# A change to a kernel

A Trainium2 kernel in Tile for eight cores. Each change is traced through the code before it is run; then its result is given, and at the end why.

## The inputs

From the reference program:

~~~python
kernel_name = 'mk_prb_d1_jaxref_r8_ec47f4'
_drawn_inputs = setup_float32
def setup_float32(seed: int=0):
    np.random.seed(seed)
    _w = jnp.asarray
    def _L0_attn_setup():
        import jax, jax.numpy as jnp
        import numpy as np
        import math
        N_HEADS = 16
        def _rope_cache(seq_len, head_dim, dtype):
            half = head_dim // 2
            inv_freq = 1.0 / 10000.0 ** (jnp.arange(half, dtype=jnp.float32) / half)
            t = jnp.arange(seq_len, dtype=jnp.float32)
            freqs = jnp.einsum('t,f->tf', t, inv_freq)
            cos = jnp.repeat(jnp.cos(freqs), 2, axis=-1).astype(dtype)
            sin = jnp.repeat(jnp.sin(freqs), 2, axis=-1).astype(dtype)
            return (cos, sin)
        def _rotate_half(x):
            x1 = x[..., ::2]
            x2 = x[..., 1::2]
            return jnp.stack((-x2, x1), axis=-1).reshape(x.shape)
        key = jax.random.key(0)
        ks = jax.random.split(key, 5)
        B, T, D = (2, 256, 256)
        s = 1.0 / math.sqrt(D)
        return {'x': jax.random.normal(ks[0], (B, T, D), dtype=jnp.float32), 'Wq': jax.random.normal(ks[1], (D, D), dtype=jnp.float32) * s, 'Wk': jax.random.normal(ks[2], (D, D), dtype=jnp.float32) * s, 'Wv': jax.random.normal(ks[3], (D, D), dtype=jnp.float32) * s, 'Wo': jax.random.normal(ks[4], (D, D), dtype=jnp.float32) * s}
    _L0_attn_in = _L0_attn_setup()
    def _L0_ffn_setup():
        import jax, jax.numpy as jnp
        import numpy as np
        BF16 = jnp.bfloat16
        E4M3 = jnp.float8_e4m3fn
        FEATURES = 256
        HIDDEN = 1024
        B, S = (4, 256)
        def _qdot(x, w, out_dtype=BF16):
            return jnp.dot(x.astype(E4M3), w.astype(E4M3), preferred_element_type=out_dtype)
        key = jax.random.key(0)
        k1, k2, k3 = jax.random.split(key, 3)
        x = jax.random.normal(k1, (B, S, FEATURES), dtype=BF16)
        w_gating = jax.random.normal(k2, (2, FEATURES, HIDDEN), dtype=jnp.float32) / np.sqrt(FEATURES)
        w_linear = jax.random.normal(k3, (HIDDEN, FEATURES), dtype=jnp.float32) / np.sqrt(HIDDEN)
        return {'x': x, 'w_gating': w_gating, 'w_linear': w_linear}
    _L0_ffn_in = _L0_ffn_setup()
    _d = {'L0_attn_x': _L0_attn_in['x'], 'L0_attn_Wq': _L0_attn_in['Wq'], 'L0_attn_Wk': _L0_attn_in['Wk'], 'L0_attn_Wv': _L0_attn_in['Wv'], 'L0_attn_Wo': _L0_attn_in['Wo'], 'L0_ffn_w_gating': _L0_ffn_in['w_gating'], 'L0_ffn_w_linear': _L0_ffn_in['w_linear']}
    _x0 = _d['L0_attn_x']
    _d['L0_attn_x'] = jax.random.normal(jax.random.fold_in(jax.random.key(0), 1), (4, 512, 256), dtype=_x0.dtype)
    del _x0
    return _d
def setup_float32(seed=0):
    import zlib
    import numpy as np
    out = dict(_drawn_inputs(seed))
    spreads = {}
    factors = {}
    for name, (base, spread) in spreads.items():
        noise = np.random.default_rng([zlib.crc32(name.encode()), seed]).standard_normal(out[name].shape)
        drawn = base * np.exp(spread * noise) if base else spread * noise
        out[name] = jnp.asarray(drawn.astype(out[name].dtype))
    for name, factor in factors.items():
        out[name] = (out[name] * factor).astype(out[name].dtype)
    return out
def setup_inputs():
    return {k: jnp.asarray(v).astype(jnp.bfloat16) for k, v in setup_float32(0).items()}
~~~

## The kernel

This version passes the check below.

~~~python
import numpy as np
from concourse import mybir
from concourse.libnrt import CoreAddress, get_dma_mask_from_physical
from concourse.replica_groups import logical_to_physical_core_id
BF = mybir.dt.bfloat16
F16 = mybir.dt.float16
F32 = mybir.dt.float32
U16 = mybir.dt.uint16
ALU = mybir.AluOpType
ACT = mybir.ActivationFunctionType
MAGIC = 1.5 * 2.0 ** 30
EPS = 1e-5
SQ = 2.0 ** -8
def input_shard_spec():
    return {
        "L0_attn_x": (("core_a", "core_b"), None, None),
        "L0_attn_Wq": ("hbm", None),
        "L0_attn_Wk": ("hbm", None),
        "L0_attn_Wv": ("hbm", None),
        "L0_attn_Wo": (None, "hbm"),
        "L0_ffn_w_gating": (None, None, "hbm"),
        "L0_ffn_w_linear": ("hbm", None),
    }
def route(arm, rank):
    tgt = logical_to_physical_core_id(arm.logical - arm.logical % 8 + rank, arm.node_id_4)
    pc = CoreAddress.from_physical(tgt)
    return dict(pid=pc.pnc, routing_id=pc.rid, dma_engine_mask=get_dma_mask_from_physical(int(arm) % 128, tgt))
def consts():
    perm = np.zeros((128, 256), np.float32)
    for h in range(8):
        for j in range(16):
            perm[16 * h + j, 32 * h + j] = 1.0
        for i in range(8):
            perm[16 * h + 2 * i + 1, 32 * h + 16 + 2 * i] = -1.0
            perm[16 * h + 2 * i, 32 * h + 16 + 2 * i + 1] = 1.0
    ident = np.eye(128, dtype=np.float32)
    fold = np.zeros((128, 128), np.float32)
    for a in range(4):
        for s in range(32):
            for r in range(32):
                if s % 16 == r % 16:
                    fold[32 * a + s, 32 * a + r] = 1.0
    inv = 1.0 / 10000.0 ** (np.arange(8, dtype=np.float32) / 8)
    fr = np.arange(512, dtype=np.float32)[None, :] * inv[:, None]
    cos = np.repeat(np.cos(fr), 2, axis=0)
    sin = np.repeat(np.sin(fr), 2, axis=0)
    table = np.tile(np.concatenate([cos, sin], axis=0), (4, 1))
    return np.concatenate([ident, perm, fold, table], axis=1).astype(np.float16)
def kernel(tc, ins, outs):
    nc = tc.nc
    x, out = ins["L0_attn_x"], outs[0]
    wq, wk, wv, wo = (ins["L0_attn_" + n] for n in ("Wq", "Wk", "Wv", "Wo"))
    wg, wl = ins["L0_ffn_w_gating"], ins["L0_ffn_w_linear"]
    cdram = nc.inline_tensor(consts())
    with tc.sbuf_pool(name="sbuf", bufs=1) as sb, tc.psum_pool(name="ps", bufs=1) as ps:
        big = lambda n: ps.tile([128, 2, 512], F32, name=n, tag="big", bufs=3)
        acc = lambda n: ps.tile([128, 512], F32, name=n, tag="acc", bufs=2)
        xt = [sb.tile([128, 256], BF, name=f"x{t}") for t in range(4)]
        cst = sb.tile([128, 1024], F16, name="cst")
        wk_s, wq_s, wv_s = (sb.tile([128, 256], BF, name=n) for n in ("wk_s", "wq_s", "wv_s"))
        wo_s = sb.tile([128, 2, 128], BF, name="wo_s")
        wg_s = sb.tile([128, 2, 2, 512], BF, name="wg_s")
        wl_s = sb.tile([128, 4, 256], BF, name="wl_s")
        for t in range(4):
            nc.sync.dma_start(out=xt[t][:], in_=x[0, t * 128:(t + 1) * 128, :])
        nc.scalar.dma_start(out=cst[:, 0:512], in_=cdram[:, 0:512])
        nc.scalar.dma_start(out=wk_s[:], in_=wk[:, :])
        nc.scalar.dma_start(out=wq_s[:], in_=wq[:, :])
        nc.sync.dma_start(out=cst[:, 512:1024], in_=cdram[:, 512:1024])
        nc.sync.dma_start(out=wv_s[:], in_=wv[:, :])
        nc.sync.dma_start(out=wg_s[:, 0], in_=wg[0].rearrange("(c p) n -> p c n", p=128))
        nc.sync.dma_start(out=wg_s[:, 1], in_=wg[1].rearrange("(c p) n -> p c n", p=128))
        nc.sync.dma_start(out=wl_s[:], in_=wl[:, :].rearrange("(c p) d -> p c d", p=128))
        nc.sync.dma_start(out=wo_s[:], in_=wo[:, :].rearrange("(c p) k -> p c k", p=128))
        ident, perm, fold, table = cst[:, 0:128], cst[:, 128:384], cst[:, 384:512], cst[:, 512:1024]
        epst = sb.tile([128, 1], F32, name="epst")
        nc.gpsimd.memset(epst[:], EPS)
        ones = sb.tile([128, 32], BF, name="ones")
        nc.gpsimd.memset(ones[:], 1.0)
        vp = sb.tile([128, 4, 8, 32], BF, name="vp")
        nc.gpsimd.memset(vp[:, :, :, 16:32], 0.0)
        wop = sb.tile([128, 2, 8, 32], BF, name="wop")
        nc.gpsimd.memset(wop[:, :, :, 16:32], 0.0)
        st = sb.tile([128, 4, 6], F32, name="st")
        mv = sb.tile([128, 4, 2], F32, name="mv")
        lnv = sb.tile([128, 4], F32, name="lnv")
        rstd = sb.tile([128, 4], F32, name="rstd")
        xnT = sb.tile([128, 2, 512], F16, name="xnT")
        xqT = sb.tile([128, 2, 512], F16, name="xqT")
        xn = [sb.tile([128, 256], F16, name=f"xn{t}") for t in range(4)]
        for t2 in range(2):
            for t in (2 * t2, 2 * t2 + 1):
                nc.vector.bn_stats(out=st[:, t, :], in_=xt[t][:])
                nc.vector.bn_aggr(out=mv[:, t, :], in_=st[:, t, :])
            s2 = slice(2 * t2, 2 * t2 + 2)
            nc.scalar.activation(out=lnv[:, s2], in_=mv[:, s2, 1], func=ACT.Ln, bias=epst[:], scale=1.0)
            nc.scalar.activation(out=rstd[:, s2], in_=lnv[:, s2], func=ACT.Exp, scale=-0.5)
            for t in (2 * t2, 2 * t2 + 1):
                nc.vector.tensor_scalar(out=xn[t][:], in0=xt[t][:], scalar1=mv[:, t, 0:1], scalar2=rstd[:, t:t + 1],
                                        op0=ALU.subtract, op1=ALU.mult)
                tp = ps.tile([128, 2, 128], F16, name="tp", tag="acc", bufs=2)
                for c in range(2):
                    nc.tensor.transpose(tp[:, c, :], xn[t][:, c * 128:(c + 1) * 128], ident)
                nc.scalar.copy(out=xnT[:, :, t * 128:(t + 1) * 128], in_=tp[:])
        for t2 in range(2):
            s = slice(256 * t2, 256 * t2 + 256)
            nc.vector.tensor_scalar(out=xqT[:, :, s], in0=xnT[:, :, s], scalar1=SQ, scalar2=None, op0=ALU.mult)
            nc.vector.tensor_scalar(out=xqT[:, :, s].bitcast(U16), in0=xqT[:, :, s].bitcast(U16), scalar1=MAGIC, scalar2=MAGIC,
                                    op0=ALU.add, op1=ALU.subtract)
        wT = {}
        for n, w_s in (("k", wk_s), ("q", wq_s)):
            p = acc("w" + n)
            for c in range(2):
                nc.tensor.matmul(p[:, c * 256:(c + 1) * 256], w_s[:, c * 128:(c + 1) * 128], perm, start=True, stop=True)
            wT[n] = sb.tile([128, 512], BF, name="wT" + n)
            nc.vector.tensor_copy(out=wT[n][:], in_=p[:])
        p = acc("wvp")
        for c in range(2):
            nc.tensor.matmul(p[:, c * 128:(c + 1) * 128], wv_s[:, c * 128:(c + 1) * 128], ident, start=True, stop=True)
        wvT = sb.tile([128, 256], BF, name="wvT")
        nc.vector.tensor_copy(out=wvT[:], in_=p[:, 0:256])
        kp = sb.tile([128, 2, 512], BF, name="kp")
        kf = sb.tile([128, 2, 512], BF, name="kf")
        qp = sb.tile([128, 2, 512], BF, name="qp")
        def proj(n, dst):
            p = big("pr" + n)
            for g in range(2):
                for c in range(2):
                    nc.tensor.matmul(p[:, g, :], wT[n][:, c * 256 + g * 128:c * 256 + (g + 1) * 128], xnT[:, c, :], start=c == 0, stop=c == 1)
                nc.vector.tensor_tensor(out=dst[:, g, :], in0=p[:, g, :], in1=table, op=ALU.mult)
        proj("k", kp)
        p = big("fk")
        for g in range(2):
            nc.tensor.matmul(p[:, g, :], fold, kp[:, g, :], start=True, stop=True)
            nc.scalar.copy(out=kf[:, g, :], in_=p[:, g, :])
        proj("q", qp)
        p = acc("pv")
        for kb in range(4):
            for c in range(2):
                nc.tensor.matmul(p[:, kb * 128:(kb + 1) * 128], xnT[:, c, kb * 128:(kb + 1) * 128], wvT[:, c * 128:(c + 1) * 128], start=c == 0, stop=c == 1)
        nc.vector.tensor_copy(out=vp[:, :, :, 0:16], in_=p[:].rearrange("p (k h d) -> p k h d", k=4, h=8))
        wgq = sb.tile([128, 2, 2, 512], F16, name="wgq")
        wlq = sb.tile([128, 4, 256], F16, name="wlq")
        for u in range(2):
            nc.gpsimd.tensor_scalar(out=wgq[:, u], in0=wg_s[:, u], scalar1=SQ, scalar2=None, op0=ALU.mult)
            nc.vector.tensor_scalar(out=wgq[:, u].bitcast(U16), in0=wgq[:, u].bitcast(U16), scalar1=MAGIC, scalar2=MAGIC, op0=ALU.add, op1=ALU.subtract)
        nc.gpsimd.tensor_scalar(out=wlq[:], in0=wl_s[:], scalar1=SQ, scalar2=None, op0=ALU.mult)
        nc.vector.tensor_scalar(out=wlq[:].bitcast(U16), in0=wlq[:].bitcast(U16), scalar1=MAGIC, scalar2=MAGIC, op0=ALU.add, op1=ALU.subtract)
        hx = [sb.tile([128, 256], BF, name=f"hx{t}") for t in range(4)]
        for t in range(4):
            nc.gpsimd.tensor_scalar(out=hx[t][:], in0=xt[t][:], scalar1=0.5, scalar2=None, op0=ALU.mult)
        nc.gpsimd.tensor_copy(out=wop[:, :, :, 0:16], in_=wo_s[:].rearrange("p c (h j) -> p c h j", h=8))
        p = acc("wop")
        for g in range(2):
            for c in range(2):
                nc.tensor.matmul(p[:, g * 256 + c * 128:g * 256 + (c + 1) * 128], wop[:, c, 4 * g:4 * g + 4, :].rearrange("p h j -> p (h j)"), ident, start=True, stop=True)
        woT = sb.tile([128, 2, 256], BF, name="woT")
        nc.vector.tensor_scalar(out=woT[:].rearrange("p g d -> p (g d)"), in0=p[:], scalar1=2.0 ** -16, scalar2=None, op0=ALU.mult)
        attn = [sb.tile([128, 512], BF, name=f"attn{g}") for g in range(2)]
        for g in range(2):
            o_ps, l_ps = acc(f"o{g}"), acc(f"l{g}")
            for pr in range(2):
                for ch, blocks in enumerate((((0, 0),), ((1, 0), (3, 384)), ((2, 0),))):
                    width = sum(512 - 128 * kb for kb, _ in blocks)
                    s_ps = big("s")
                    pt = sb.tile([128, 2, 512], BF, name="pt", tag="pt", bufs=6)
                    for kb, off in blocks:
                        n = 512 - 128 * kb
                        for i in range(2):
                            a = 2 * pr + i
                            nc.tensor.matmul(s_ps[:, i, off:off + n], kf[32 * a:32 * a + 32, g, kb * 128:(kb + 1) * 128],
                                             qp[32 * a:32 * a + 32, g, kb * 128:512], start=True, stop=True, tile_position=(32 * a, 0))
                    nc.scalar.activation(out=pt[:, :, 0:width], in_=s_ps[:, :, 0:width], func=ACT.Exp, scale=0.25)
                    for kb, off in blocks:
                        nc.gpsimd.affine_select(out=pt[:, :, off:off + 128], in_=pt[:, :, off:off + 128], pattern=[[0, 2], [1, 128]],
                                                compare_op=ALU.is_ge, fill=0.0, base=0, channel_multiplier=-1)
                    for kb, off in blocks:
                        n = 512 - 128 * kb
                        for i in range(2):
                            a = 2 * pr + i
                            for dst, w in ((o_ps, vp[:, kb, 4 * g + a, :]), (l_ps, ones[:])):
                                nc.tensor.matmul(dst[32 * a:32 * a + 32, kb * 128:512], w, pt[:, i, off:off + n], start=kb == 0, stop=kb == 2,
                                                 skip_group_check=True, tile_position=(0, 32 * a))
            rl = sb.tile([128, 512], F32, name="rl", tag="rl", bufs=2)
            nc.vector.reciprocal(out=rl[:], in_=l_ps[:])
            nc.vector.tensor_tensor(out=attn[g][:], in0=o_ps[:], in1=rl[:], op=ALU.mult)
        act = sb.tile([128, 4, 512], F16, name="act")
        for i in range(4):
            p = big("ff")
            for u in range(2):
                for c in range(2):
                    nc.tensor.matmul(p[:, u, :], wgq[:, u, c, i * 128:(i + 1) * 128], xqT[:, c, :], start=c == 0, stop=c == 1)
            gt = sb.tile([128, 512], BF, name="gt", tag="gt", bufs=2)
            nc.scalar.activation(out=gt[:], in_=p[:, 0, :], func=ACT.Gelu_apprx_tanh, scale=65536.0)
            nc.vector.scalar_tensor_tensor(out=act[:, i, :], in0=p[:, 1, :], scalar=256.0, in1=gt[:], op0=ALU.mult, op1=ALU.mult)
            nc.vector.tensor_scalar(out=act[:, i, :].bitcast(U16), in0=act[:, i, :].bitcast(U16), scalar1=MAGIC, scalar2=MAGIC, op0=ALU.add, op1=ALU.subtract)
        mine = [sb.tile([128, 256], BF, name=f"mine{t}") for t in range(4)]
        every = [sb.tile([128, 4, 2, 256], BF, name=f"every{t}") for t in range(4)]
        fin = [sb.tile([128, 4, 256], BF, name=f"fin{t}") for t in range(4)]
        for t in range(4):
            p = acc("fo")
            s = slice(t * 128, (t + 1) * 128)
            for g in range(2):
                nc.tensor.matmul(p[:, 0:256], attn[g][:, s], woT[:, g, :], start=g == 0, stop=False)
            for i in range(4):
                nc.tensor.matmul(p[:, 0:256], act[:, i, s], wlq[:, i, :], start=False, stop=i == 3)
            nc.vector.scalar_tensor_tensor(out=mine[t][:], in0=p[:, 0:256], scalar=65536.0, in1=hx[t][:], op0=ALU.mult, op1=ALU.add)
        outv = out[:, :, :].rearrange("b (t p) d -> p b t d", p=128)
        with tc.collective(replica_groups=[list(range(8))], shared_outs=[e[:] for e in every], sems=4) as cc:
            for arm in tc.SwitchCoreId([mybir.EngineType.Pool, mybir.EngineType.SP, mybir.EngineType.DVE], n=128):
                r = arm.logical % 8
                rt = route(arm, 0)
                for t in range(4):
                    cc.remote_dma(every[t][:, r // 2, r % 2, :], mine[t][:], remote_sem=cc.sems[t], **rt)
                if r == 0:
                    tot = sum(bin(get_dma_mask_from_physical(
                        logical_to_physical_core_id(arm.logical + q, arm.node_id_4), int(arm) % 128)).count("1") for q in range(8))
                    for t in range(4):
                        cc.wait_inc(cc.sems[t], tot, acquire=[every[t][:]])
                        nc.vector.tensor_tensor(out=fin[t][:], in0=every[t][:, :, 0, :], in1=every[t][:, :, 1, :], op=ALU.add)
                        nc.sync.dma_start(out=outv[:, :, t, :], in_=fin[t][:])
~~~

## The check

Each version is built for the chip and then run in the instruction-level simulator with its race detector on. The run must end, and the outputs must be finite and agree with the reference within bounds. A version can fail by a data race, a semaphore race, a deadlock, NaN or inf, wrong values, a read of memory that it has not written, or a refusal by the build. The simulator fills memory that was never written with NaN and refuses most reads of bytes that still belong to an earlier tile. Tile gives a tile its slot at its first write; tiles of one tag take their slots in the order in which the code first writes them, while other ready work may be reordered; a deadlock over slots is found when the kernel is built.

## Change 1, to the kernel above

~~~diff
--- before.py
+++ after.py
@@ -1,16 +1,20 @@
 import numpy as np
-from concourse import mybir
+from concourse import bass, mybir
 from concourse.libnrt import CoreAddress, get_dma_mask_from_physical
 from concourse.replica_groups import logical_to_physical_core_id
 BF = mybir.dt.bfloat16
 F16 = mybir.dt.float16
 F32 = mybir.dt.float32
+I32 = mybir.dt.int32
 U16 = mybir.dt.uint16
 ALU = mybir.AluOpType
 ACT = mybir.ActivationFunctionType
+ENG = mybir.EngineType
+AX = mybir.AxisListType
 MAGIC = 1.5 * 2.0 ** 30
 EPS = 1e-5
 SQ = 2.0 ** -8
+SAFE = 1e18
 def input_shard_spec():
     return {
         "L0_attn_x": (("core_a", "core_b"), None, None),
@@ -25,27 +29,24 @@
     tgt = logical_to_physical_core_id(arm.logical - arm.logical % 8 + rank, arm.node_id_4)
     pc = CoreAddress.from_physical(tgt)
     return dict(pid=pc.pnc, routing_id=pc.rid, dma_engine_mask=get_dma_mask_from_physical(int(arm) % 128, tgt))
+def bf16_bits(a):
+    return (a.astype(np.float32).view(np.uint32) >> 16).astype(np.uint16).view(np.float16)
 def consts():
-    perm = np.zeros((128, 256), np.float32)
-    for h in range(8):
-        for j in range(16):
-            perm[16 * h + j, 32 * h + j] = 1.0
-        for i in range(8):
-            perm[16 * h + 2 * i + 1, 32 * h + 16 + 2 * i] = -1.0
-            perm[16 * h + 2 * i, 32 * h + 16 + 2 * i + 1] = 1.0
+    perm = np.zeros((128, 2, 2, 4, 16), np.float32)
+    for g in range(2):
+        for a in range(4):
+            for j in range(16):
+                perm[16 * (2 * a + g) + j, 0, g, a, j] = 1.0
+                perm[16 * (2 * a + g) + (j ^ 1), 1, g, a, j] = 1.0
     ident = np.eye(128, dtype=np.float32)
-    fold = np.zeros((128, 128), np.float32)
-    for a in range(4):
-        for s in range(32):
-            for r in range(32):
-                if s % 16 == r % 16:
-                    fold[32 * a + s, 32 * a + r] = 1.0
+    s = np.arange(128)
+    fold = ((s[:, None] // 32 == s[None, :] // 32) & (s[:, None] % 16 == s[None, :] % 16)).astype(np.float32)
     inv = 1.0 / 10000.0 ** (np.arange(8, dtype=np.float32) / 8)
     fr = np.arange(512, dtype=np.float32)[None, :] * inv[:, None]
     cos = np.repeat(np.cos(fr), 2, axis=0)
-    sin = np.repeat(np.sin(fr), 2, axis=0)
-    table = np.tile(np.concatenate([cos, sin], axis=0), (4, 1))
-    return np.concatenate([ident, perm, fold, table], axis=1).astype(np.float16)
+    sin = np.stack([-np.sin(fr), np.sin(fr)], axis=1).reshape(16, 512)
+    table = np.tile(np.concatenate([cos, sin], axis=0), (4, 1)).astype(np.float16)
+    return np.concatenate([ident.astype(np.float16), bf16_bits(ident), bf16_bits(perm.reshape(128, 256)), bf16_bits(fold), table], axis=1)
 def kernel(tc, ins, outs):
     nc = tc.nc
     x, out = ins["L0_attn_x"], outs[0]
@@ -53,34 +54,46 @@
     wg, wl = ins["L0_ffn_w_gating"], ins["L0_ffn_w_linear"]
     cdram = nc.inline_tensor(consts())
     with tc.sbuf_pool(name="sbuf", bufs=1) as sb, tc.psum_pool(name="ps", bufs=1) as ps:
-        big = lambda n: ps.tile([128, 2, 512], F32, name=n, tag="big", bufs=3)
-        acc = lambda n: ps.tile([128, 512], F32, name=n, tag="acc", bufs=2)
+        big = lambda n: ps.tile([128, 2, 512], F32, name=n, tag="big", bufs=2)
+        ff = lambda n, dt=F32: ps.tile([128, 512], dt, name=n, tag="ff", bufs=2)
+        nc.scalar.preload_act_table_set("natural_log_exp_and_others")
+        every = [sb.tile([128, 4, 2, 256], BF, name=f"every{t}") for t in range(4)]
         xt = [sb.tile([128, 256], BF, name=f"x{t}") for t in range(4)]
-        cst = sb.tile([128, 1024], F16, name="cst")
+        cst = sb.tile([128, 1152], F16, name="cst")
         wk_s, wq_s, wv_s = (sb.tile([128, 256], BF, name=n) for n in ("wk_s", "wq_s", "wv_s"))
         wo_s = sb.tile([128, 2, 128], BF, name="wo_s")
         wg_s = sb.tile([128, 2, 2, 512], BF, name="wg_s")
         wl_s = sb.tile([128, 4, 256], BF, name="wl_s")
         for t in range(4):
-            nc.sync.dma_start(out=xt[t][:], in_=x[0, t * 128:(t + 1) * 128, :])
-        nc.scalar.dma_start(out=cst[:, 0:512], in_=cdram[:, 0:512])
-        nc.scalar.dma_start(out=wk_s[:], in_=wk[:, :])
-        nc.scalar.dma_start(out=wq_s[:], in_=wq[:, :])
-        nc.sync.dma_start(out=cst[:, 512:1024], in_=cdram[:, 512:1024])
+            eng = nc.sync if t % 2 == 0 else nc.scalar
+            eng.dma_start(out=xt[t][:], in_=x[0, t * 128:(t + 1) * 128, :])
+        nc.scalar.dma_start(out=cst[:, 0:640], in_=cdram[:, 0:640])
+        nc.sync.dma_start(out=wk_s[:], in_=wk[:, :])
+        nc.sync.dma_start(out=wq_s[:], in_=wq[:, :])
+        nc.sync.dma_start(out=cst[:, 640:1152], in_=cdram[:, 640:1152])
         nc.sync.dma_start(out=wv_s[:], in_=wv[:, :])
         nc.sync.dma_start(out=wg_s[:, 0], in_=wg[0].rearrange("(c p) n -> p c n", p=128))
         nc.sync.dma_start(out=wg_s[:, 1], in_=wg[1].rearrange("(c p) n -> p c n", p=128))
         nc.sync.dma_start(out=wl_s[:], in_=wl[:, :].rearrange("(c p) d -> p c d", p=128))
         nc.sync.dma_start(out=wo_s[:], in_=wo[:, :].rearrange("(c p) k -> p c k", p=128))
-        ident, perm, fold, table = cst[:, 0:128], cst[:, 128:384], cst[:, 384:512], cst[:, 512:1024]
+        id16 = cst[:, 0:128]
+        idbf, perm, fold = (cst[:, a:b].bitcast(BF) for a, b in ((128, 256), (256, 512), (512, 640)))
+        table = cst[:, 640:1152]
+        warm = sb.tile([128, 512], BF, name="warm")
+        nc.vector.memset(warm[:], 0.0)
         epst = sb.tile([128, 1], F32, name="epst")
         nc.gpsimd.memset(epst[:], EPS)
-        ones = sb.tile([128, 32], BF, name="ones")
-        nc.gpsimd.memset(ones[:], 1.0)
+        ones = sb.tile([128, 2, 32], BF, name="ones")
+        nc.gpsimd.memset(ones[:], 0.0)
+        for g in range(2):
+            nc.gpsimd.memset(ones[:, g, 16 * g:16 * g + 16], 1.0)
+        col1 = sb.tile([128, 1], BF, name="col1")
+        nc.gpsimd.memset(col1[:], 1.0)
         vp = sb.tile([128, 4, 8, 32], BF, name="vp")
-        nc.gpsimd.memset(vp[:, :, :, 16:32], 0.0)
-        wop = sb.tile([128, 2, 8, 32], BF, name="wop")
-        nc.gpsimd.memset(wop[:, :, :, 16:32], 0.0)
+        nc.gpsimd.memset(vp[:], 0.0)
+        for i in range(12):
+            p = ff("warmp")
+            nc.tensor.matmul(p[:], warm[:, 0:128], warm[:], start=True, stop=True)
         st = sb.tile([128, 4, 6], F32, name="st")
         mv = sb.tile([128, 4, 2], F32, name="mv")
         lnv = sb.tile([128, 4], F32, name="lnv")
@@ -100,70 +113,73 @@
                                         op0=ALU.subtract, op1=ALU.mult)
                 tp = ps.tile([128, 2, 128], F16, name="tp", tag="acc", bufs=2)
                 for c in range(2):
-                    nc.tensor.transpose(tp[:, c, :], xn[t][:, c * 128:(c + 1) * 128], ident)
+                    nc.tensor.transpose(tp[:, c, :], xn[t][:, c * 128:(c + 1) * 128], id16)
                 nc.scalar.copy(out=xnT[:, :, t * 128:(t + 1) * 128], in_=tp[:])
-        for t2 in range(2):
-            s = slice(256 * t2, 256 * t2 + 256)
-            nc.vector.tensor_scalar(out=xqT[:, :, s], in0=xnT[:, :, s], scalar1=SQ, scalar2=None, op0=ALU.mult)
-            nc.vector.tensor_scalar(out=xqT[:, :, s].bitcast(U16), in0=xqT[:, :, s].bitcast(U16), scalar1=MAGIC, scalar2=MAGIC,
-                                    op0=ALU.add, op1=ALU.subtract)
         wT = {}
         for n, w_s in (("k", wk_s), ("q", wq_s)):
-            p = acc("w" + n)
+            p = ff("w" + n, BF)
             for c in range(2):
-                nc.tensor.matmul(p[:, c * 256:(c + 1) * 256], w_s[:, c * 128:(c + 1) * 128], perm, start=True, stop=True)
+                for v in range(2):
+                    nc.tensor.transpose(p[:, (2 * v + c) * 128:(2 * v + c + 1) * 128], w_s[:, c * 128:(c + 1) * 128], perm[:, v * 128:(v + 1) * 128])
             wT[n] = sb.tile([128, 512], BF, name="wT" + n)
-            nc.vector.tensor_copy(out=wT[n][:], in_=p[:])
-        p = acc("wvp")
+            nc.vector.tensor_copy(out=wT[n][:].rearrange("p (k v j) -> p v k j", v=2, j=16),
+                              in_=p[:].rearrange("p (v k j) -> p v k j", v=2, j=16))
+        p = ff("wvp", BF)
         for c in range(2):
-            nc.tensor.matmul(p[:, c * 128:(c + 1) * 128], wv_s[:, c * 128:(c + 1) * 128], ident, start=True, stop=True)
+            nc.tensor.transpose(p[:, c * 128:(c + 1) * 128], wv_s[:, c * 128:(c + 1) * 128], idbf)
         wvT = sb.tile([128, 256], BF, name="wvT")
         nc.vector.tensor_copy(out=wvT[:], in_=p[:, 0:256])
         kp = sb.tile([128, 2, 512], BF, name="kp")
         kf = sb.tile([128, 2, 512], BF, name="kf")
         qp = sb.tile([128, 2, 512], BF, name="qp")
-        def proj(n, dst):
-            p = big("pr" + n)
-            for g in range(2):
+        fk = {}
+        for g in range(2):
+            for n, dst in (("k", kp), ("q", qp)):
+                p = ps.tile([128, 512], F32, name="pr", tag="acc", bufs=2)
                 for c in range(2):
-                    nc.tensor.matmul(p[:, g, :], wT[n][:, c * 256 + g * 128:c * 256 + (g + 1) * 128], xnT[:, c, :], start=c == 0, stop=c == 1)
-                nc.vector.tensor_tensor(out=dst[:, g, :], in0=p[:, g, :], in1=table, op=ALU.mult)
-        proj("k", kp)
-        p = big("fk")
-        for g in range(2):
-            nc.tensor.matmul(p[:, g, :], fold, kp[:, g, :], start=True, stop=True)
-            nc.scalar.copy(out=kf[:, g, :], in_=p[:, g, :])
-        proj("q", qp)
-        p = acc("pv")
+                    nc.tensor.matmul(p[:], wT[n][:, c * 256 + g * 128:c * 256 + (g + 1) * 128], xnT[:, c, :], start=c == 0, stop=c == 1)
+                nc.vector.tensor_tensor(out=dst[:, g, :], in0=p[:], in1=table, op=ALU.mult)
+                if n == "k":
+                    p = ps.tile([128, 512], F32, name="fk", tag="acc", bufs=2)
+                    nc.tensor.matmul(p[:], fold, kp[:, g, :], start=True, stop=True)
+                    nc.scalar.copy(out=kf[:, g, :], in_=p[:])
+        p = ff("pv")
         for kb in range(4):
             for c in range(2):
                 nc.tensor.matmul(p[:, kb * 128:(kb + 1) * 128], xnT[:, c, kb * 128:(kb + 1) * 128], wvT[:, c * 128:(c + 1) * 128], start=c == 0, stop=c == 1)
-        nc.vector.tensor_copy(out=vp[:, :, :, 0:16], in_=p[:].rearrange("p (k h d) -> p k h d", k=4, h=8))
+        vrow = vp[:].rearrange("p k h d -> p (k h d)")
+        vdst = bass.AP(tensor=vrow.tensor, offset=vrow.offset, ap=[vrow.ap[0], [64, 16], [48, 2], [1, 16]])
+        nc.vector.tensor_copy(out=vdst, in_=p[:].rearrange("p (k g d) -> p k g d", k=16, g=2))
+        def quant(ap):
+            nc.vector.tensor_scalar(out=ap.bitcast(U16), in0=ap.bitcast(U16), scalar1=MAGIC, scalar2=MAGIC, op0=ALU.add, op1=ALU.subtract)
         wgq = sb.tile([128, 2, 2, 512], F16, name="wgq")
         wlq = sb.tile([128, 4, 256], F16, name="wlq")
+        nc.vector.tensor_scalar(out=xqT[:], in0=xnT[:], scalar1=SQ, scalar2=None, op0=ALU.mult)
+        quant(xqT[:])
         for u in range(2):
-            nc.gpsimd.tensor_scalar(out=wgq[:, u], in0=wg_s[:, u], scalar1=SQ, scalar2=None, op0=ALU.mult)
-            nc.vector.tensor_scalar(out=wgq[:, u].bitcast(U16), in0=wgq[:, u].bitcast(U16), scalar1=MAGIC, scalar2=MAGIC, op0=ALU.add, op1=ALU.subtract)
-        nc.gpsimd.tensor_scalar(out=wlq[:], in0=wl_s[:], scalar1=SQ, scalar2=None, op0=ALU.mult)
-        nc.vector.tensor_scalar(out=wlq[:].bitcast(U16), in0=wlq[:].bitcast(U16), scalar1=MAGIC, scalar2=MAGIC, op0=ALU.add, op1=ALU.subtract)
+            nc.vector.tensor_scalar(out=wgq[:, u], in0=wg_s[:, u], scalar1=SQ, scalar2=None, op0=ALU.mult)
+            quant(wgq[:, u])
+        nc.vector.tensor_scalar(out=wlq[:], in0=wl_s[:], scalar1=SQ, scalar2=None, op0=ALU.mult)
+        quant(wlq[:])
         hx = [sb.tile([128, 256], BF, name=f"hx{t}") for t in range(4)]
         for t in range(4):
-            nc.gpsimd.tensor_scalar(out=hx[t][:], in0=xt[t][:], scalar1=0.5, scalar2=None, op0=ALU.mult)
-        nc.gpsimd.tensor_copy(out=wop[:, :, :, 0:16], in_=wo_s[:].rearrange("p c (h j) -> p c h j", h=8))
-        p = acc("wop")
+            nc.vector.tensor_scalar(out=hx[t][:], in0=xt[t][:], scalar1=0.5, scalar2=None, op0=ALU.mult)
+        p = ff("wop", BF)
+        for c in range(2):
+            nc.tensor.transpose(p[:, c * 128:(c + 1) * 128], wo_s[:, c, :], idbf)
+        woT = sb.tile([128, 256], BF, name="woT")
+        nc.vector.tensor_scalar(out=woT[:], in0=p[:, 0:256], scalar1=2.0 ** -16, scalar2=None, op0=ALU.mult)
+        attn = sb.tile([128, 512], BF, name="attn")
+        o_ps = ps.tile([128, 512], F32, name="o_ps", tag="acc", bufs=2)
+        l_ps = ps.tile([128, 512], F32, name="l_ps", tag="acc", bufs=2)
         for g in range(2):
-            for c in range(2):
-                nc.tensor.matmul(p[:, g * 256 + c * 128:g * 256 + (c + 1) * 128], wop[:, c, 4 * g:4 * g + 4, :].rearrange("p h j -> p (h j)"), ident, start=True, stop=True)
-        woT = sb.tile([128, 2, 256], BF, name="woT")
-        nc.vector.tensor_scalar(out=woT[:].rearrange("p g d -> p (g d)"), in0=p[:], scalar1=2.0 ** -16, scalar2=None, op0=ALU.mult)
-        attn = [sb.tile([128, 512], BF, name=f"attn{g}") for g in range(2)]
-        for g in range(2):
-            o_ps, l_ps = acc(f"o{g}"), acc(f"l{g}")
-            for pr in range(2):
-                for ch, blocks in enumerate((((0, 0),), ((1, 0), (3, 384)), ((2, 0),))):
-                    width = sum(512 - 128 * kb for kb, _ in blocks)
+            for ch, blocks in enumerate((((0, 0),), ((1, 0), (3, 384)), ((2, 0),))):
+                width = sum(512 - 128 * kb for kb, _ in blocks)
+                pts = []
+                for pr in range(2):
                     s_ps = big("s")
                     pt = sb.tile([128, 2, 512], BF, name="pt", tag="pt", bufs=6)
+                    pts.append(pt)
                     for kb, off in blocks:
                         n = 512 - 128 * kb
                         for i in range(2):
@@ -174,40 +190,87 @@
                     for kb, off in blocks:
                         nc.gpsimd.affine_select(out=pt[:, :, off:off + 128], in_=pt[:, :, off:off + 128], pattern=[[0, 2], [1, 128]],
                                                 compare_op=ALU.is_ge, fill=0.0, base=0, channel_multiplier=-1)
-                    for kb, off in blocks:
-                        n = 512 - 128 * kb
-                        for i in range(2):
-                            a = 2 * pr + i
-                            for dst, w in ((o_ps, vp[:, kb, 4 * g + a, :]), (l_ps, ones[:])):
-                                nc.tensor.matmul(dst[32 * a:32 * a + 32, kb * 128:512], w, pt[:, i, off:off + n], start=kb == 0, stop=kb == 2,
-                                                 skip_group_check=True, tile_position=(0, 32 * a))
-            rl = sb.tile([128, 512], F32, name="rl", tag="rl", bufs=2)
-            nc.vector.reciprocal(out=rl[:], in_=l_ps[:])
-            nc.vector.tensor_tensor(out=attn[g][:], in0=o_ps[:], in1=rl[:], op=ALU.mult)
+                for kb, off in blocks:
+                    n = 512 - 128 * kb
+                    for dst, w in ((o_ps, lambda h: vp[:, kb, h, :]), (l_ps, lambda h: ones[:, g, :])):
+                        for a in range(4):
+                            nc.tensor.matmul(dst[32 * a:32 * a + 32, kb * 128:512], w(2 * a + g), pts[a // 2][:, a % 2, off:off + n],
+                                             start=g == 0 and kb == 0, stop=g == 1 and kb == 2, skip_group_check=True, tile_position=(0, 32 * a))
+        gff = sb.tile([128, 2, 4, 512], BF, name="gff")
+        for i in range(4):
+            for u in range(2):
+                p = ff("gf")
+                for c in range(2):
+                    nc.tensor.matmul(p[:], wgq[:, u, c, i * 128:(i + 1) * 128], xqT[:, c, :], start=c == 0, stop=c == 1)
+                nc.vector.tensor_scalar(out=gff[:, u, i, :], in0=p[:], scalar1=65536.0 if u == 0 else 256.0, scalar2=None, op0=ALU.mult)
+        lnl = sb.tile([128, 512], F32, name="lnl")
+        rl = sb.tile([128, 512], F32, name="rl")
+        lmax = sb.tile([128, 2], F32, name="lmax")
+        safe = sb.tile([128, 1], BF, name="safe")
+        nc.scalar.activation(out=lnl[:], in_=l_ps[:], func=ACT.Ln)
+        nc.scalar.activation(out=rl[:], in_=lnl[:], func=ACT.Exp, scale=-1.0, accum_out=lmax[:, 1:2])
+        nc.vector.reduce_max(out=lmax[:, 0:1], in_=l_ps[:], axis=AX.X)
+        nc.vector.tensor_tensor(out=attn[:], in0=o_ps[:], in1=rl[:], op=ALU.mult)
+        lind = sb.tile([128, 2], F32, name="lind")
+        nc.vector.tensor_scalar(out=lind[:], in0=lmax[:], scalar1=SAFE, scalar2=None, op0=ALU.is_lt)
+        nc.vector.tensor_tensor(out=safe[:], in0=lind[:, 0:1], in1=lind[:, 1:2], op=ALU.mult)
+        cnt = ff("cnt")
+        nc.tensor.matmul(cnt[0:1, 0:1], safe[:], col1[:], start=True, stop=True)
+        flag = sb.tile([1, 1], I32, name="flag")
+        nc.vector.tensor_copy(out=flag[:], in_=cnt[0:1, 0:1])
         act = sb.tile([128, 4, 512], F16, name="act")
+        gt = sb.tile([128, 4, 512], BF, name="gt")
         for i in range(4):
-            p = big("ff")
-            for u in range(2):
-                for c in range(2):
-                    nc.tensor.matmul(p[:, u, :], wgq[:, u, c, i * 128:(i + 1) * 128], xqT[:, c, :], start=c == 0, stop=c == 1)
-            gt = sb.tile([128, 512], BF, name="gt", tag="gt", bufs=2)
-            nc.scalar.activation(out=gt[:], in_=p[:, 0, :], func=ACT.Gelu_apprx_tanh, scale=65536.0)
-            nc.vector.scalar_tensor_tensor(out=act[:, i, :], in0=p[:, 1, :], scalar=256.0, in1=gt[:], op0=ALU.mult, op1=ALU.mult)
-            nc.vector.tensor_scalar(out=act[:, i, :].bitcast(U16), in0=act[:, i, :].bitcast(U16), scalar1=MAGIC, scalar2=MAGIC, op0=ALU.add, op1=ALU.subtract)
+            nc.scalar.activation(out=gt[:, i, :], in_=gff[:, 0, i, :], func=ACT.Gelu_apprx_tanh)
+            nc.vector.tensor_tensor(out=act[:, i, :], in0=gff[:, 1, i, :], in1=gt[:, i, :], op=ALU.mult)
+            quant(act[:, i, :])
+        engines = (ENG.SP, ENG.Pool, ENG.Activation, ENG.PE, ENG.DVE)
+        ok = nc.values_load(flag[0:1, 0:1], engines=engines, min_val=0, max_val=128)
+        with tc.If(ok < 128):
+            strip = sb.tile([128, 896], F32, name="strip")
+            nc.gpsimd.memset(strip[:], 0.0)
+            nc.gpsimd.affine_select(out=strip[:], in_=strip[:], pattern=[[-1, 896]], compare_op=ALU.is_ge, fill=-1e30,
+                                    base=384, channel_multiplier=1)
+            with tc.For_i(0, 512, 128) as u:
+                qs = bass.ds(u, 128)
+                o2 = ff("o2")
+                for h in range(8):
+                    a, g = h // 2, h % 2
+                    s2 = big("s2")
+                    qsl = sb.tile([128, 128], BF, name="qsl", tag="qsl", bufs=2)
+                    nc.vector.tensor_copy(out=qsl[32 * a:32 * a + 32, :], in_=qp[32 * a:32 * a + 32, g, qs])
+                    nc.tensor.matmul(s2[:, 0, :], qsl[32 * a:32 * a + 32, :], kf[32 * a:32 * a + 32, g, :], start=True, stop=True, tile_position=(32 * a, 0))
+                    sm = sb.tile([128, 512], F32, name="sm", tag="sm", bufs=2)
+                    nc.vector.tensor_tensor(out=sm[:], in0=s2[:, 0, :], in1=strip[:, bass.ds(384 - u, 512)], op=ALU.add)
+                    rm = sb.tile([128, 3], F32, name="rm", tag="rm", bufs=2)
+                    nc.vector.reduce_max(out=rm[:, 0:1], in_=sm[:], axis=AX.X)
+                    nc.vector.tensor_scalar(out=rm[:, 1:2], in0=rm[:, 0:1], scalar1=-0.25, scalar2=None, op0=ALU.mult)
+                    pe = sb.tile([128, 512], F32, name="pe", tag="pe", bufs=2)
+                    nc.scalar.activation(out=pe[:], in_=sm[:], func=ACT.Exp, scale=0.25, bias=rm[:, 1:2], accum_out=rm[:, 2:3])
+                    nc.vector.reciprocal(out=rm[:, 0:1], in_=rm[:, 2:3])
+                    pb = sb.tile([128, 512], BF, name="pb", tag="pb", bufs=2)
+                    nc.vector.tensor_scalar(out=pb[:], in0=pe[:], scalar1=rm[:, 0:1], scalar2=None, op0=ALU.mult)
+                    pT = ps.tile([128, 512], BF, name="pT", tag="big", bufs=2)
+                    for kb in range(4):
+                        nc.tensor.transpose(pT[:, kb * 128:(kb + 1) * 128], pb[:, kb * 128:(kb + 1) * 128], idbf)
+                    pTs = sb.tile([128, 512], BF, name="pTs", tag="pTs", bufs=2)
+                    nc.vector.tensor_copy(out=pTs[:], in_=pT[:])
+                    for kb in range(4):
+                        nc.tensor.matmul(o2[32 * a:32 * a + 32, 0:128], vp[:, kb, h, :], pTs[:, kb * 128:(kb + 1) * 128],
+                                         start=g == 0 and kb == 0, stop=g == 1 and kb == 3, skip_group_check=True, tile_position=(0, 32 * a))
+                nc.vector.tensor_copy(out=attn[:, qs], in_=o2[:, 0:128])
         mine = [sb.tile([128, 256], BF, name=f"mine{t}") for t in range(4)]
-        every = [sb.tile([128, 4, 2, 256], BF, name=f"every{t}") for t in range(4)]
         fin = [sb.tile([128, 4, 256], BF, name=f"fin{t}") for t in range(4)]
         for t in range(4):
-            p = acc("fo")
+            p = ff("fo")
             s = slice(t * 128, (t + 1) * 128)
-            for g in range(2):
-                nc.tensor.matmul(p[:, 0:256], attn[g][:, s], woT[:, g, :], start=g == 0, stop=False)
             for i in range(4):
-                nc.tensor.matmul(p[:, 0:256], act[:, i, s], wlq[:, i, :], start=False, stop=i == 3)
+                nc.tensor.matmul(p[:, 0:256], act[:, i, s], wlq[:, i, :], start=i == 0, stop=False)
+            nc.tensor.matmul(p[:, 0:256], attn[:, s], woT[:], start=False, stop=True)
             nc.vector.scalar_tensor_tensor(out=mine[t][:], in0=p[:, 0:256], scalar=65536.0, in1=hx[t][:], op0=ALU.mult, op1=ALU.add)
         outv = out[:, :, :].rearrange("b (t p) d -> p b t d", p=128)
         with tc.collective(replica_groups=[list(range(8))], shared_outs=[e[:] for e in every], sems=4) as cc:
-            for arm in tc.SwitchCoreId([mybir.EngineType.Pool, mybir.EngineType.SP, mybir.EngineType.DVE], n=128):
+            for arm in tc.SwitchCoreId([ENG.Pool, ENG.SP, ENG.DVE], n=128):
                 r = arm.logical % 8
                 rt = route(arm, 0)
                 for t in range(4):
~~~

### Trace

1. The hunks in order.
 - Imports and constants: `bass`, `I32`, `ENG`, `AX`, `SAFE`.
 - `consts()`: perm becomes (128, v, g, a, j), sin carries a sign, and bf16 bit patterns are stored in an F16 array 1152 wide.
 - PSUM tags: "big" goes from 3 to 2 slots, "ff" is new with 2 slots, "acc" stays at 2. `every` moves up and the loads are reordered.
 - `warm`, `ones` [128,2,32], `col1`, `vp` fully zeroed, 12 warm-up matmuls.
 - Weight permutes become transposes. The projections use "acc" and V is scattered by a hand-built AP.
 - Quantisation and `hx` move to VectorE. `woT` becomes [128,256].
 - Attention accumulates both g into one `o_ps`/`l_ps`. `gff` is staged in SBUF. The reciprocal becomes Ln then Exp.
 - A flag is loaded into registers, and an `If` holds a slow softmax.
 - `fo` takes the act matmuls first, then one attn matmul.

2. PSUM space. "big" is [128,2,512] F32, two banks, times 2 = 4. "ff" is one bank times 2 = 2. "acc" is one bank times 2 = 2. The total is 8 of 8. `pT` (1 KiB) under "big" fits its slot. SBUF: the new tiles are about 8 KiB for `gff` plus roughly 20 KiB in the branch, and the whole is near 125 KiB of about 208, so space closes.

3. Does `cst` cover every view? ident F16 is 0:128, bf16 ident 128:256, perm 256:512, fold 512:640, table 640:1152. The views `(128, 256), (256, 512), (512, 640)` and `cst[:, 640:1152]` match, and the two DMAs write 0:640 and 640:1152. `bf16_bits` of 1.0 is 0x3F80, a finite F16, and concatenating F16 arrays keeps the bits.

4. Weight permutation. `transpose(p[:, (2v+c)*128 ...], w_s[..c..], perm[:, v*128...])` gives in.T @ perm, the form the Trainium skill states for a PE transpose (the TensorE page). For v=0, column g*64+a*16+j takes row 16(2a+g)+j. For v=1 it takes row 16(2a+g)+(j^1). Each half is a true permutation, so every output is a single input value. Output BF equals input BF. The PSUM page warns that 2-byte transposes write pairs and clear bits; here runs are 128 long, start even and nothing accumulates, so that warning does not bite.
 The copy reads p as (v k j) and writes (k v j) with k = c*8+g*4+a: destination c*256+g*128+32a+16v+j. The projection matmul slices `c * 256 + g * 128`, which agrees. First element c=0,g=0,a=0,v=0 lands at 0; last c=1,g=1,a=3,v=1,j=15 lands at 511.

5. Rope. Row 32a+j is x[j]·cos. Row 32a+16+j is x[j^1] times -sin for even j and +sin for odd j, that is -x[2i+1]sin and x[2i]sin. These are the old signs moved into the table. `fold` sums s%16==r%16 inside a quadrant, so kf holds roped k twice, and its dot with the two halves of qp is the right score for head 2a+g.

6. V scatter. `ap=[vrow.ap[0], [64, 16], [48, 2], [1, 16]]`: source column (kb*4+a)*32+g*16+d goes to (kb*4+a)*64+48g+d. In `vp` terms that is kb*256+(2a+g)*32+16g+d. The maximum is 960+48+15 = 1023, inside the 1024-element row, and dim 0 alone steps partitions. Are the other halves defined? `nc.gpsimd.memset(vp[:], 0.0)` fills them. Whether the dependency tracker sees the raw AP: it keeps `vrow.tensor`, so it names the same tile.

7. Accumulation over g. Start is `g == 0 and kb == 0`, covering columns 0:512 of quadrant a; blocks run kb 0, 1, 3, 2 and then again for g=1; stop is at g=1, kb=2. For a=0 to 3 the quadrants differ, so no start clears another group's bits. g=0 fills rows 32a..+15 and adds zero to the rest; g=1 does the reverse. `ones[:, g, 16g:16g+16]` mirrors this in `l_ps`, so no row of `l_ps` is zero and Ln is finite.
 The lambdas use kb and g within the same trip. `pts[a // 2][:, a % 2, ...]` picks the tile of pr = a//2. The scores of a chunk use two "big" slots and each is freed by its Exp, so there is no cycle. Within a slot, i=0 and i=1 are different banks, so different row tiles do not meet.

8. Slot order. "acc": tp×4, then pr k0, fk0, pr q0, pr k1, fk1, pr q1, o_ps, l_ps; each earlier one has a reader that ends it and needs nothing later. "ff": warmp×12 (no reader), wk, wq, wvp, pv, wop, gf×8, cnt, o2, fo. `gf` needs only wgq and xqT. `cnt` waits on attention, which holds no "ff" slot. No deadlock appears.

9. Normalisation and flag. ScalarE reads `l_ps` for Ln while VectorE runs `reduce_max` on the same bank: a collision? Tile serialises two engines on one bank within a tensor. `accum_out=lmax[:, 1:2]` and column 0 are both written before `lind`. `attn` takes one PSUM input and one SBUF input, which is legal. Does accum_out need an earlier value in memory? The Trainium skill (activation tables page) says results are added into the engine's accumulator, not into the output bytes. l is of ordinary size, so both sums stay under 1e18. `safe` is all 1, cnt = 128, flag = 128 within `max_val=128`, and `ok < 128` is false.

10. The untaken branch must still build. `strip[:, bass.ds(384 - u, 512)]`: u=0 spans 384..895, u=384 spans 0..511, of 896. The matmul operands at 32a match `tile_position=(32 * a, 0)`, and o2 at 32a matches (0, 32a). `pT` is BF from BF `pb`. Dynamic slices occur only on VectorE operands. "big" alternates s2 and pT with readers in each trip, and "ff" holds o2 alone. Nothing illegal is found. The printed lines do not show how `values_load` is built.

11. FFN. `gff` rounds the gate and up products to BF, and the input program's `_qdot` has BF16 as output dtype, so this follows the reference. Scales: up×256 is 2^-8 of the true value, then `quant`, then wlq at 2^-8, and 65536 restores it. `quant` runs after each writer on the same tile.

12. Output. `woT[k, c*128+d]` with k = 16h+j = 32a+16g+j, and `attn` rows are 32a+16g+d: they match. One group: start i==0, stop on the attn matmul. `every` keeps its own bytes, and the collective lines are unchanged in waits and counts.

13. Weighing. No certain fault was found. The riskiest new access is the hand-built `vdst`, closed by its 1023 maximum and the full memset of `vp`. Left over are the use of perm in transposes, the build of the `If` with its loop, and the register load. The forecast is a pass.

Verdict before the run: it passes the check (chance of passing: 80 in 100).

### Result

The version passed the check.

## Why change 1 passed

A near version read memory that it had not written, or went out of bounds:

~~~text
concourse.bass_interp.WorkerFailure: Worker process crashed during simulation: 1 (exit code 1), 2 (exit code 1), 3 (exit code 1), 4 (exit code 1), 5 (exit code 1), 6 (exit code 1), 7 (exit code 1), 8 (exit code 1)
Worker 1 raised RuntimeError: Attempt to read data for psum tensor wk_208 (id: 17) accessed memory that's potentially conflicting with
- warmp_162 (line 58, id: 11)
(The other workers' errors are in this exception's `raised`, and on stderr.)
~~~

From that version to this one:

~~~diff
--- before.py
+++ after.py
@@ -120,9 +120,9 @@
             p = ff("w" + n, BF)
             for c in range(2):
-                pv = p[:, c * 256:(c + 1) * 256].rearrange("p (ga v j) -> p v ga j", v=2, j=16)
-            for v in range(2):
-                nc.tensor.transpose(pv[:, v], w_s[:, c * 128:(c + 1) * 128], perm[:, v * 128:(v + 1) * 128])
+                for v in range(2):
+                    nc.tensor.transpose(p[:, (2 * v + c) * 128:(2 * v + c + 1) * 128], w_s[:, c * 128:(c + 1) * 128], perm[:, v * 128:(v + 1) * 128])
             wT[n] = sb.tile([128, 512], BF, name="wT" + n)
-            nc.vector.tensor_copy(out=wT[n][:], in_=p[:])
+            nc.vector.tensor_copy(out=wT[n][:].rearrange("p (k v j) -> p v k j", v=2, j=16),
+                              in_=p[:].rearrange("p (v k j) -> p v k j", v=2, j=16))
         p = ff("wvp", BF)
         for c in range(2):
~~~

The version holds because all 512 columns of each `ff("w" + n, BF)` tile are written before VectorE copies `p[:]`. The loops over `c` and `v` write at `p[:, (2 * v + c) * 128:(2 * v + c + 1) * 128]`: starts 0 and 256 for c=0, then 128 and 384 for c=1. The copy reads (v k j) and writes (k v j), so each projection slice gets its cos and sin rows.

In the near version `for v in range(2):` stood outside `for c in range(2):`. After the first loop `pv` named only columns 256:512, and both transposes used `w_s[:, 128:256]`. Columns 0:256 were never written, yet `in_=p[:]` read them. The slot had belonged to a warm-up matmul's tile, so the message names `wk_208` and `warmp_162`; it names the pair. Which copy columns it met first is not printed; 0:256 follow from the code.

The rule, from the check's text and the message: for most reads, a tile that reuses a slot may be read only where it has been written. The warm-up tiles share tag "ff", so their bytes are what the slot holds where the new tile has not written. The chip was not run. By the Trainium skill's PSUM page, a 1- or 2-byte transpose puts each element at its own address with unit step and aligned even runs; the 128-column outputs have both.

The trace in hindsight. Step 4 decided it: it derived the transposes' destinations and traced the copy from 0 to 511, though it did not list the four starts or link them to the `warmp` tiles in step 8. Step 13 called `vdst` riskiest; the near run failed where the copy read columns that the transposes had left unwritten.

False: step 2, "near 125 KiB": the printed tiles sum to about 114 KiB per partition. Step 2, "roughly 20 KiB in the branch": about 16 KiB (`strip` 3584, `qsl` 512, `sm` 4096, `pe` 4096, `pb` 2048, `pTs` 2048 bytes). Step 9, "both sums": column 0 of `lmax` is a `reduce_max`.

Step 10 left `values_load` unseen; the pass settles that it, the `If` and its loop build, while the branch's arithmetic is not run if the flag is 128, as step 9 expects.

To carry over. Where a change writes a reused PSUM slot piece by piece in nested loops and then copies the whole tile, list the start of every write and check that together they cover every column the copy reads.
